# A change to a kernel

A Trainium2 kernel in raw Bass. Each change is traced through the code before it is run; then its result is given, and at the end why.

## The inputs

From the reference program:

~~~python
kernel_name = 'mk_vit_tower_postln_d2_tok_img768_r4_66b065'
~~~

The reference program's inputs, by name, type and shape:

~~~text
x: float32 [32, 3, 84, 84]
L0_tok_conv_w: float32 [192, 3, 16, 16]
L0_tok_conv_b: float32 [192]
L0_tok_pos_table: float32 [1024, 192]
L0_attn_Wq: float32 [192, 48]
L0_attn_Wkv: float32 [192, 384]
L0_attn_Wproj: float32 [192, 192]
L0_attn_bproj: float32 [192]
L0_ffn_Wg: float32 [192, 8]
L0_ffn_W1: float32 [8, 192, 768]
L0_ffn_b1: float32 [8, 768]
L0_ffn_W2: float32 [8, 768, 192]
L0_ffn_b2: float32 [8, 192]
L1_attn_Wq: float32 [192, 384]
L1_attn_Wk: float32 [192, 384]
L1_attn_Wv: float32 [192, 192]
L1_attn_lambda_p: float32 [12, 1, 1]
L1_attn_Wo: float32 [192, 192]
L1_attn_bo: float32 [192]
L1_ffn_Wg: float32 [8, 192]
L1_ffn_bg: float32 [8]
L1_ffn_Wqkv: float32 [576, 192]
L1_ffn_bqkv: float32 [576]
L1_ffn_Wproj: float32 [192, 192]
L1_ffn_bproj: float32 [192]
L1_ffn_A: float32 [8, 16, 192]
L1_ffn_ba: float32 [8, 16]
L1_ffn_Bm: float32 [8, 576, 16]
L1_ffn_bb: float32 [8, 576]
~~~

## The kernel

This version passes the check below. Parts that the changes do not touch are left out, as marked.

~~~python
from contextlib import ExitStack
import concourse.bass as bass
from concourse import mybir
F32 = mybir.dt.float32
F32R = mybir.dt.float32r
BF16 = mybir.dt.bfloat16
I32 = mybir.dt.int32
ALU = mybir.AluOpType
ACT = mybir.ActivationFunctionType
AX = mybir.AxisListType
B, CIN, IMG, PATCH = 32, 3, 84, 16
SIDE = 32
NB = IMG // PATCH
N = NB * NB
T = B * N
C = 192
CA, CB = 128, C - 128
# ... lines 18 to 22 left out
IG = 4
G = B // IG
GT = IG * N
HALF = T // 2
# ... lines 27 to 37 left out
H0, D0 = 8, 24
HG0 = H0 // 2
CH = HG0 * D0
KV = 2 * C
WC = 256
# ... lines 43 to 47 left out
MOEC = [("tri", 128), ("every", 128), ("iota128", 128), ("ids", 3 * PICKS), ("thr", THR), ("before", (E + 1) * E), ("over", E),
        ("iota_blk", NBLK), ("spare_row", NBLK)]
EXACT = 3 * 128 + 3 * PICKS
W0A = [("wkv0", KV), ("wq0", 128), ("wp0", 2 * C), ("wg0", E)]
W0B = [("wkv0", KV), ("wq0", 128), ("wg0", E), ("b2", C)]
# ... lines 53 to 57 left out
def view(ap, dims):
    return bass.AP(tensor=ap.tensor, offset=ap.offset, ap=[list(ap.ap[0])] + [list(d) for d in dims])
def build(nc, io):
    with ExitStack() as ctx:
        def sb(name, shape, dt=F32, scope=ctx):
            return scope.enter_context(nc.sbuf_tensor(name, shape, dt))
        def sem(name):
            return ctx.enter_context(nc.semaphore(name))
        ps = ctx.enter_context(nc.psum_tensor("ps", [128, 8, 512], F32))
# ... lines 67 to 69 left out
        def col(pack, cols, name, r0=0, r1=None):
            at = 0
            for n, width in cols:
                if n == name:
                    return pack[r0:r1 if r1 else pack.shape[0], at:at + width]
                at += width
# ... lines 76 to 82 left out
        thresholds, before, over_base = (col(moec, MOEC, n) for n in ("thr", "before", "over"))
# ... lines 84 to 101 left out
        x_tok = sb("x_tok", [128, TT, C])
        h_tok = sb("h_tok", [128, TT, C])
        stats = sb("stats", [128, TT, 6])
        mv = sb("mv", [128, TT, 2])
        veps = sb("veps", [128, TT])
        rstd = sb("rstd", [128, TT])
        xa = sb("xa", [CA, TP])
        xb = sb("xb", [CB + 1, TP])
        xpa = sb("xpa", [CA, 32 * B])
        xpb = sb("xpb", [104, 32 * B])
        gate_w = sb("gate_w", [128, 8, G, E])
# ... lines 113 to 126 stand in the diff
        early.close()
        late = ExitStack()
        v_bd = sb("v_bd", [128, B, 3, 64], scope=late)
        p1 = sb("p1", [128, 2, 3, HQ, 32], scope=late)
        ob = sb("ob", [CB + 1, T], scope=late)
        hwT = sb("hwT", [128, 32 * B], scope=late)
        with ExitStack() as moe:
            sb("below_wqk", [128, 2624], scope=moe)
            wqk_hi = sb("wqk_hi", [128, 4 * C], F32R, scope=moe)
            wqk_lo = sb("wqk_lo", [128, 4 * C], F32R, scope=moe)
# ... lines 137 to 147 left out
        with ExitStack() as first:
# ... lines 149 to 151 left out
            wkv_hi = sb("wkv_hi", [128, 2, KV], F32R, scope=first)
            wkv_lo = sb("wkv_lo", [128, 2, KV], F32R, scope=first)
# ... lines 154 to 191 left out
        v_f = sb("v_f", [128, G, C])
        hw_tok = sb("hw_tok", [128, G, 128])
# ... lines 194 to 206 left out
        pool_set = sem("pool_set")
        vbd_zero = sem("vbd_zero")
        warm_set, pos_in = sem("warm_set"), sem("pos_in")
        pos_ready = sem("pos_ready")
        pat_high, pat_low = sem("pat_high"), sem("pat_low")
        chunk_done, conv_done = sem("chunk_done"), sem("conv_done")
        tail_copied, tail_summed = sem("tail_copied"), sem("tail_summed")
        x0_done = sem("x0_done")
        x0_high, x0_low, x0_tails = sem("x0_high"), sem("x0_low"), sem("x0_tails")
        wkv_high, wkv_low = sem("wkv_high"), sem("wkv_low")
# ... lines 217 to 223 stand in the diff
        s0_shifted, s0_exp = sem("s0_shifted"), sem("s0_exp")
        inv_ready, a0_ready, a0_last = sem("inv_ready"), sem("a0_ready"), sem("a0_last")
        a0T_ready, a0T_done = sem("a0T_ready"), sem("a0T_done")
        o0_ready, o0_act, o0_dve = sem("o0_ready"), sem("o0_act"), sem("o0_dve")
        proj_ready = sem("proj_ready")
        summed = sem("summed")
        veps_ready, rstd_ready = sem("veps_ready"), sem("rstd_ready")
        x_ready = sem("x_ready")
        dve_chain = sem("dve_chain")
        x_cast, x_split, x_twice = sem("x_cast"), sem("x_split"), sem("x_twice")
# ... lines 234 to 262 left out
        def spread(dst, src, j):
            whole = 512 // N
            cut = 512 - whole * N
            if j == 0:
                return [(view(dst[:, 0:1], [[32, whole], [1, N]]), view(src[:, 0:1], [[N, whole], [1, N]])),
                        (dst[:, 32 * whole:32 * whole + cut], src[:, whole * N:512])]
            rest = N - cut
            return [(dst[:, 32 * whole + cut:32 * whole + N], src[:, 0:rest]),
                    (view(dst[:, 32 * (whole + 1):32 * (whole + 1) + 1], [[32, B - whole - 1], [1, N]]),
                     view(src[:, rest:rest + 1], [[N, B - whole - 1], [1, N]]))]
        def dense(x):
            return x.rearrange("p (b n) -> p b n", n=N)
        def unpadded(x):
            return view(x[:, 0:1], [[32, B], [1, N]])
# ... lines 277 to 283 left out
        def images(x, n):
            return view(x[:, 32 * HALF_IMG * n:32 * HALF_IMG * n + 1], [[32, HALF_IMG], [1, N]])
# ... lines 286 to 294 left out
            return j + sum(b < j for b in B2_AFTER)
        Y_ENDS = {y_uses(j): (ys_done, j + 1) for j in range(NBLK)} | {y_uses(j) + 1: (b2_done, p + 1) for j, p in B2_AFTER.items()}
        def queries_out(quad, n):
            par, a = quad // 2, quad % 2
            rr = slice(32 * quad, 32 * quad + 32)
            return (q0[rr, par, a, 8 * n:8 * n + 8, :],
                    view(ps[rr, 6 + n, N * par:N * par + 1], [[2 * N, 8], [1, N]]))
        def slotted(x, n):
            return view(x[:, 16 * B * n:16 * B * n + 1], [[32, B // 2], [1, N]])
# ... lines 304 to 310 stand in the diff
                n0 = (rr - 2 * h * N) % 4
                count = len(range(n0, 2 * N, 4))
                src = ps[32 * h:32 * h + D0, O0_BANK[half], n0:n0 + 1]
                at = 2 * HALF * half + (2 * h * N + n0) // 4
                dst = o0[32 * rr:32 * rr + D0, at:at + 1]
                pairs.append((view(dst, [[16 * N, 2], [2 * N, B // 4], [1, count]]),
                              view(src, [[512, 2], [2 * N, B // 4], [4, count]])))
# ... lines 318 to 325 stand in the diff
        def _(sp):
            def load(dst, src, s):
                sp.dma_start(dst, src).then_inc(s, 16)
                return 16
            for k in range(KCH):
                load(pat[:, k, :], io["pat"][128 * k:128 * k + 128, :], patch_in[k])
                if k == 1:
                    load(pos_t[:, :, :], io["pos_t"].rearrange("p (s n) -> p s n", s=2), pos_in)
            load(w0a[:, :], io["w0a"], w0_in)
# ... lines 335 to 347 left out
            for p in range(PAIRS):
# ... lines 349 to 351 left out
                load(io["x_rows"][128 * t0:128 * t0 + n * (t1 - t0), :].rearrange("(t p) c -> p t c", p=n), x_tok[0:n, t0:t1, :], rows_out)
# ... lines 353 to 360 left out
            for p in range(PAIRS):
                t0, t1 = 2 * p, min(2 * p + 2, TT)
                n = rows(t0)
                for k in range(TOPK):
                    r0 = T * k + 128 * t0
                    load(y2[0:n, t0:t1, k, :], io["y_rows"][r0:r0 + n * (t1 - t0), :].rearrange("(t p) c -> p t c", p=n), y2_in[p])
            for t in range(TT):
                sp.wait_ge(x_ready, 3 * TT + t + 1)
                load(io["out"][128 * t:128 * t + rows(t), :], x_tok[0:rows(t), t, :], out_sent)
            sp.wait_ge(out_sent, 16 * TT)
        @block.gpsimd
        def _(pool):
            count = {}
            def fill(ap, value, s):
                pool.memset(ap, value).then_inc(s, 1)
                count[s] = count.get(s, 0) + 1
                pool.wait_ge(s, count[s])
            fill(xpb[:, :], 0.0, pool_set)
            fill(xpb[CB:CB + 1, :], 1.0, pool_set)
# ... lines 380 to 386 stand in the diff
            fill(xa[:, T:TP], 0.0, pool_set)
            fill(xb[0:CB, T:TP], 0.0, pool_set)
            fill(mv[:, :, :], 1.0, pool_set)
            fill(neg_half[:, :], -0.5, pool_set)
            fill(xb[CB:CB + 1, :], 1.0, pool_set)
            pool.wait_ge(wkv_high, 3)
            pool.tensor_tensor(wkv_lo[:, 0, :], wkv0a, wkv_hi[:, 0, :].bitcast(F32), ALU.subtract).then_inc(wkv_low, 1)
            pool.wait_ge(wkv_low, 1)
            pool.tensor_tensor(wkv_lo[0:CB, 1, :], wkv0b, wkv_hi[0:CB, 1, :].bitcast(F32), ALU.subtract).then_inc(wkv_low, 1)
            pool.wait_ge(wkv_low, 2)
            pool.tensor_tensor(wkv_lo[CB:128, 1, :], wkv0b, wkv_hi[0:CB, 1, :].bitcast(F32), ALU.subtract).then_inc(wkv_low, 1)
            pool.wait_ge(wkv_low, 3)
            def low_first(n):
                pool.wait_ge(x0_done, 2 * n + 2)
                pool.wait_ge(x0_high, 2 * n + 2)
                pool.tensor_tensor(slotted(x0_tail[CB:128], n), dense_half(xpb[0:CB], n), slotted(x0_tail[0:CB], n).bitcast(F32), ALU.subtract).then_inc(x0_tails, 1)
# ... lines 403 to 405 left out
            for r in range(3):
                pool.wait_ge(inv_ready, r + 1)
                wait(pool, a0T_ready, r - 1)
                for gg in range(2):
                    out, part, inv = weighted0(r, gg)
                    ins = pool.tensor_tensor(out, part, inv, ALU.mult)
                ins.then_inc(a0_ready, 1)
                pool.wait_ge(a0_ready, r + 1)
            def rsqrt(layer):
                for pair in range(PAIRS):
                    ts = slice(2 * pair, min(2 * pair + 2, TT))
# ... lines 417 to 420 left out
            fill(xgb[CB:CB + 1, :, :], 1.0, vbd_zero)
            pool.wait_ge(proj_ready, TT)
            fill(v_bd[:, :, :, :], 0.0, vbd_zero)
            fill(p1[:, :, :, :, N:32], 0.0, vbd_zero)
            fill(ob[CB:CB + 1, :], 1.0, vbd_zero)
            fill(hwT[:, :], 0.0, vbd_zero)
            fill(lam[:, :, :, :], 1.0, vbd_zero)
            fill(xpa[:, :], 0.0, vbd_zero)
            fill(xpb[0:CB, :], 0.0, vbd_zero)
            def split_wqk():
                pool.wait_ge(wqk_cast, 2)
                pool.tensor_tensor(wqk_lo[:, :], wqk1a, wqk_hi[:, :].bitcast(F32), ALU.subtract).then_inc(wqk_split, 1)
                pool.wait_ge(wqk_split, 1)
                pool.tensor_tensor(wqk_tail[CB:128, :], wqk1b, wqk_tail[0:CB, :].bitcast(F32), ALU.subtract).then_inc(wqk_split, 1)
# ... lines 435 to 456 left out
            fill(qT[:, :, :, HALF:HALF + 8], 0.0, vbd_zero)
            fill(xt_lo[CB:128, :].bitcast(F32), 0.0, vbd_zero)
            rsqrt(1)
            def low_parts(n):
# ... lines 461 to 465 left out
                pool.tensor_tensor(tokens(x_lo, n), images(xpa, n), tokens(x_hi, n).bitcast(F32), ALU.subtract).then_inc(x_split, 1)
                pool.wait_ge(x_cast, 3 * n + 2)
                pool.tensor_tensor(tokens(xt_lo[0:CB], n), images(xpb[0:CB], n), tokens(xt_hi[0:CB], n).bitcast(F32), ALU.subtract).then_inc(x_split, 1)
            def place_values(call, n, first, last):
                pool.wait_ge(v_flat, 4 * call + 2 * n + 2)
                if call:
                    pool.wait_ge(o1_ready, G)
                pool.wait_ge(x_split, 2 * n + 2)
                for k in range(first, last):
                    i, h = k // HQ, k % HQ
                    src = view(v_f[32 * i:32 * i + 32, 4 * n, 16 * h:16 * h + 1], [[C, 4], [64, 3], [1, 16]])
                    dst = view(v_bd[32 * h:32 * h + 32, 4 * n * IG + i, 0, 16 * h:16 * h + 1], [[IG * C, 4], [64, 3], [1, 16]])
# ... lines 478 to 493 left out
            add_sets(2)
            pool.wait_ge(p1_ready, 3)
            place_values(0, 1, 4, 10)
            add_sets(3)
            pool.wait_ge(p1_ready, 4)
            place_values(0, 1, 10, 16)
            for g in range(4, G):
                add_sets(g)
            rsqrt(2)
# ... lines 503 to 509 stand in the diff
        @block.tensor
        def _(pe):
            def keep_busy(bank, n, width=128):
                for _ in range(n):
                    pe.matmul(ps[:, bank, 0:width], ident, w1a[:, 0:width] if width > 128 else ident, start=True, stop=True)
            def to_channels(layer, first, tiles):
                for t in tiles:
                    n = rows(t)
                    at = 128 * (t % 4)
# ... lines 519 to 527 left out
                    pe.transpose(ps[:, first + t // 4, at:at + n], x_tok[0:n, t, 0:CA], ident[0:n, 0:n])
                    pe.transpose(ps[0:CB, first + 2 + t // 4, at:at + n], x_tok[0:n, t, CA:C], ident[0:n, 0:n]).then_inc(xT_ready, 1)
# ... lines 530 to 534 left out
            for k in range(KCH):
                hi, lo = pat_hi[:, k % 2, :], pat_lo[:, k % 2, :]
                first, final = k == 0, k == KCH - 1
                for n in range(2):
                    tok = slice(WC + HALF * n, WC + HALF * n + HALF)
                    pe.wait_ge(pat_high, 3 * k + n + 2)
                    pe.matmul(ps[:, n, 0:HALF], hi[:, 0:CA], hi[:, tok], start=first, stop=False)
                pe.wait_ge(pat_low, 4 * k + 2)
                for n in range(2):
                    tok = slice(WC + HALF * n, WC + HALF * n + HALF)
                    pe.matmul(ps[:, n, 0:HALF], lo[:, 0:CA], hi[:, tok], start=False, stop=False)
                    pe.matmul(ps[:, 2 + n, 0:HALF], hi[:, CA:WC], hi[:, tok], start=first, stop=False)
                for n in range(2):
                    tok = slice(CA + HALF * n, CA + HALF * n + HALF)
                    pe.wait_ge(pat_low, 4 * k + n + 3)
                    pe.matmul(ps[:, n, 0:HALF], hi[:, 0:CA], lo[:, tok], start=False, stop=final)
                    mm = pe.matmul(ps[:, 2 + n, 0:HALF], hi[:, CA:WC], lo[:, tok], start=False, stop=final)
# ... lines 552 to 555 left out
            def queries(n):
                tok = slice(HALF * n, HALF * n + HALF)
                pe.wait_ge(x0_done, 2 * n + 2)
                pe.matmul(ps[:, 6 + n, 0:HALF], wq0a, xpa[:, tok], start=True, stop=False)
                pe.matmul(ps[:, 6 + n, 0:HALF], wq0b, xpb[0:CB + 1, tok], start=False, stop=True).then_inc(q0_ready, 1)
            def keys_values(g):
                out = ps[:, 4 + g % 2, 0:KV]
                if g == 0:
                    pe.wait_ge(wkv_low, 3)
                if g % 4 == 0:
# ... lines 566 to 571 stand in the diff
                    pe.wait_ge(x0_low, g // 4 + 1)
                pe.matmul(out, padded(x0_lo, g), wkv_hi[:, 0, :], start=False, stop=False)
                if g % 4 == 0:
                    pe.wait_ge(x0_tails, g // 4 + 1)
                pe.matmul(out, padded(x0_tail, g), wkv_hi[:, 1, :], start=False, stop=False)
# ... lines 577 to 590 stand in the diff
                    pe.wait_ge(a0_ready, r + 1)
# ... lines 592 to 597 stand in the diff
                                      a0[:, r % 2, j // 2, 2 * (j % 2):2 * (j % 2) + 2, :, :], ident)
                mm.then_inc(a0T_ready, 1)
            def by_queries(r):
                pe.wait_ge(a0T_done, r + 1)
                if r == 0:
                    pe.wait_ge(q0_act, 2)
                    pe.wait_ge(q0_dve, 2)
                if r == 2:
                    pe.wait_ge(s0_shifted, 4)
                for j in range(4):
# ... lines 608 to 611 left out
            def residual(t):
                n, cols = rows(t), slice(128 * t, 128 * t + rows(t))
                out = tok_bank(2, t)
                pe.matmul(out[:, 0:CA], xpa[:, cols], ident, start=(t % 2 == 0), stop=False, skip_group_check=True)
                pe.matmul(out[:, CA:C], xpb[0:CB + 1, cols], ident[0:CB + 1, 0:CB], start=False, stop=False, skip_group_check=True)
            def project0(t):
                n = rows(t)
                for s in range(2):
                    mm = pe.matmul(tok_bank(2, t), view(o0[:, 256 * t + s:256 * t + s + 1], [[2, n]]), wp0[:, s, :],
                                   start=False, stop=(s == 1), skip_group_check=True)
                mm.then_inc(proj_ready, 1)
            pe.wait_ge(w0_in, 32)
            pe.wait_ge(pool_set, PREP)
# ... lines 625 to 647 stand in the diff
            pe.wait_ge(s0_shifted, 4)
            for t in range(4):
                residual(t)
            turn_a0(2)
            by_queries(2)
            turn_a0(3)
            by_queries(3)
            pe.wait_ge(a0T_done, 4)
            for t in range(4, TT):
                residual(t)
# ... lines 658 to 662 left out
            def turn_pair(p):
                if p == 0:
                    keep_busy(1, 2)
                for t in range(2 * p, min(2 * p + 2, TT)):
                    n, at = rows(t), 128 * (t % 2)
                    pe.wait_ge(x_ready, t + 1)
                    pe.transpose(ps[:, X_BANK[p], at:at + n], x_tok[0:n, t, 0:CA], ident[0:n, 0:n])
                    mm = pe.transpose(ps[:, X_BANK[p], 256 + at:256 + at + n], x_tok[0:n, t, CB:C], ident[0:n, 0:n])
# ... lines 671 to 673 left out
            def logits(p):
                pe.wait_ge(xab_done, p + 1)
                for t in range(2 * p, min(2 * p + 2, TT)):
                    cols = slice(128 * t, 128 * t + 128)
# ... lines 678 to 689 left out
            for t in range(TT - 1):
                pe.matmul(ps[:, 5, E * (t + 1):E * (TT + 1)].rearrange("p (t e) -> p t e", e=E), every, view(pick_mask[:, t, :], [[0, TT - t], [1, E]]),
# ... lines 692 to 762 left out
            def scores(call, g, slots):
                if g >= 2:
                    pe.wait_ge(s1_shifted, G * call + g - 1)
                for bank, slot, row, stack in slots:
                    for i in range(IG):
                        tok = GT * g + N * i
                        keys = k_bd[row:row + 64, stack, :, tok:tok + N]
                        at = tok - HALF * (g // 4)
                        mm = pe.matmul(ps[32 * i:32 * i + 32, 2 * (g % 2) + bank, 4 * N * slot:4 * N * slot + 4 * N],
                                       qT[row:row + 64, stack, g // 4, at:at + 32], keys, start=True, stop=True)
                mm.then_inc(s1_ready, 1)
            def turn(call, g):
                n = G * call + g
# ... lines 776 to 781 left out
            def times_v(call, g):
                n = G * call + g
# ... lines 784 to 788 left out
                for b in range(3):
                    for i in range(IG):
                        rr = 64 * (b % 2)
                        at = (128 if b == 2 else 0) + N * i
                        mm = pe.matmul(ps[rr:rr + 64, 5, at:at + N], v_bd[:, IG * g + i, b, :],
                                       p1T[:, g % 2, b, 32 * i:32 * i + N], start=True, stop=True)
                mm.then_inc(o1_ready, 1)
            def project(call, t, wa, wb):
                pe.wait_ge(o1_done, G * call + last_group(t) + 1)
                if t >= 4 and t % 2 == 0:
                    pe.wait_ge(summed, PAIRS * (1 + call) + t // 2 - 1)
                cols = slice(128 * t, 128 * t + rows(t))
# ... lines 801 to 803 left out
            def late_steps(call, slots, wa, wb):
                for step in range(4, G + 3):
                    if step < G + 2:
                        keep_busy(2 * (step % 2), 1, 384)
                    if step < G:
# ... lines 809 to 811 left out
                    if step <= G + 1:
# ... lines 813 to 817 left out
                for t in range(TT):
                    if last_group(t) + 4 > G + 2:
# ... lines 820 to 828 left out
            def split_job(n, job):
                kind, stack = QK_ORDER[job]
                at = (2 * C if kind == "k" else 0) + 128 * stack
                cols, tok = slice(at, at + 128), slice(n * HALF, n * HALF + HALF)
# ... lines 833 to 835 left out
                pe.matmul(out, wqk_hi[:, cols], x_hi[:, tok], start=True, stop=False)
                pe.matmul(out, wqk_lo[:, cols], x_hi[:, tok], start=False, stop=False)
                pe.matmul(out, wqk_tail[:, cols], xt_hi[:, tok], start=False, stop=False)
                if job == 0:
                    pe.wait_ge(x_split, 2 * n + 2)
                pe.matmul(out, wqk_hi[:, cols], x_lo[:, tok], start=False, stop=False)
                pe.matmul(out, wqk_tail[:, cols], xt_lo[:, tok], start=False, stop=True).then_inc(qk_ready, 1)
# ... lines 843 to 886 left out
            adapters(range(4, G)).then_inc(logits_ready, 1)
# ... lines 888 to 946 left out
        def _(act):
            def copy(out, in_):
                return act.activation(out, in_, ACT.Copy)
            def channels_out(layer, first):
                for j in range(2):
                    act.wait_ge(xT_ready, TURN[layer] * TT + (4 if j == 0 else TT))
                    outs = spread(xpa, ps[:, first + j, :], j)
                    for out, in_ in outs:
                        ins = copy(out, in_)
                    ins.then_inc(xa_done, 1)
            for k in range(KCH):
# ... lines 958 to 961 left out
                copy(hi[:, 0:C], pat[:, k, 0:C]).then_inc(pat_high, 1)
                for n in range(2):
                    copy(hi[:, WC + HALF * n:WC + HALF * n + HALF], pat[:, k, C + HALF * n:C + HALF * n + HALF]).then_inc(pat_high, 1)
            act.wait_ge(w0_in, 32)
            copy(wkv_hi[:, 0, :], wkv0a).then_inc(wkv_high, 1)
            copy(wkv_hi[0:CB, 1, :], wkv0b).then_inc(wkv_high, 1)
            copy(wkv_hi[CB:128, 1, :], wkv0b).then_inc(wkv_high, 1)
            def tail_out(n):
                act.wait_ge(conv_done, n + 1)
                copy(xpb[0:CB, HALF * n:HALF * n + HALF], ps[CB:128, 2 + n, 0:HALF]).then_inc(tail_copied, 1)
            def x0_heads(n):
                act.wait_ge(x0_done, 2 * n + 1)
                copy(slotted(x0_hi, n), dense_half(xpa, n)).then_inc(x0_high, 1)
            def x0_ends(n):
                act.wait_ge(x0_done, 2 * n + 2)
# ... lines 977 to 983 stand in the diff
                    ins = copy(*queries_out(quad, n))
                ins.then_inc(q0_act, 1)
            def exp0(r):
                act.wait_ge(s0_shifted, r + 1)
                act.activation(e0[:, r % 2], s0[:, r % 2], ACT.Exp, scale=D0 ** -0.5).then_inc(s0_exp, 1)
            def a0T_out(r):
                act.wait_ge(a0T_ready, r + 1)
                copy(a0T[:, 4 * r:4 * r + 4, :], ps[:, 4 + r % 2, :]).then_inc(a0T_done, 1)
            def o0_out(half):
                act.wait_ge(o0_ready, half + 1)
                for h in (2, 3):
                    for out, in_ in reorder(h, half):
                        ins = copy(out, in_)
                ins.then_inc(o0_act, 1)
            act.wait_ge(pool_set, PREP)
            tail_out(0)
            x0_heads(0)
            tail_out(1)
            x0_ends(0)
            x0_heads(1)
            x0_ends(1)
            q0_out(0)
# ... lines 1006 to 1014 stand in the diff
            a0T_out(1)
            exp0(3)
            a0T_out(2)
            o0_out(0)
            a0T_out(3)
            o0_out(1)
            act.wait_ge(moec_in, 16)
            copy(moec_h[:, :], moec[:, 0:EXACT]).then_inc(moec_cast, 1)
            for p in range(PAIRS):
                c0, n = 256 * p, min(256, T - 256 * p)
                act.wait_ge(x_turned, p + 1)
                copy(xa[:, c0:c0 + n], ps[:, X_BANK[p], 0:n])
                copy(xb[0:CB, c0:c0 + n], ps[CB:128, X_BANK[p], 256:256 + n]).then_inc(xab_done, 1)
# ... lines 1028 to 1032 left out
            copy(wqk_hi[:, :], wqk1a).then_inc(wqk_cast, 1)
            copy(wqk_tail[0:CB, :], wqk1b).then_inc(wqk_cast, 1)
            act.wait_ge(gT_ready, 1)
            copy(gatesT[:, 0:512], ps[0:E, 0, 0:512])
            copy(gatesT[:, 512:T], ps[0:E, 1, 0:T - 512]).then_inc(gT_done, 1)
            for j in range(NBLK):
# ... lines 1039 to 1041 left out
                z = view(ps[:, z_bank(j), 0:1], [[1, HID]])
# ... lines 1043 to 1045 left out
            def channels_out_half(first, last):
# ... lines 1047 to 1050 left out
                for out, in_ in spread(xpa, ps[:, first, :], 0):
                    ins = copy(out, in_)
                ins.then_inc(ch_act, 1)
                for out, in_ in spread(xpb[0:CB], ps[0:CB, first + 2, :], 0):
                    ins = copy(out, in_)
                ins.then_inc(ch_act, 1)
            def high_parts(n):
                if n == 0:
                    act.wait_ge(ch_act, 2)
                copy(tokens(x_hi, n), images(xpa, n)).then_inc(x_cast, 1)
                copy(tokens(xt_hi[0:CB], n), images(xpb[0:CB], n)).then_inc(x_cast, 1)
                copy(tokens(xt_hi[CB:128], n), images(xpb[0:CB], n)).then_inc(x_cast, 1)
            def values_out(call, n):
# ... lines 1064 to 1066 left out
                for k in range(2):
                    g = 4 * n + 2 * k
                    copy(v_f[:, g:g + 2, :], ps[:, V_BANKS[call][n][k], :].rearrange("p (g c) -> p g c", g=2)[:, :, 0:C]).then_inc(v_flat, 1)
            def queries_done(stack, n, src):
                copy(qT[:, stack, n, 0:HALF], src).then_inc(qk_act, 1)
# ... lines 1072 to 1075 left out
            def exp_out(call, g):
                act.wait_ge(s1_shifted, G * call + g + 1)
# ... lines 1078 to 1081 left out
            def p1T_out(call, g):
                act.wait_ge(p1T_ready, G * call + g + 1)
                if g >= 2 or call:
                    act.wait_ge(o1_ready, G * call + g - 1)
                copy(p1T[:, g % 2, :, :], ps[:, 4, 0:384]).then_inc(p1T_done, 1)
            def o_out(call, g):
                act.wait_ge(o1_ready, G * call + g + 1)
                copy(oa[:, GT * g:GT * g + GT], ps[:, 5, 0:GT])
                copy(ob[0:CB, GT * g:GT * g + GT], ps[0:CB, 5, 128:128 + GT]).then_inc(o1_done, 1)
            def late_steps(call):
                for step in range(4, G + 3):
                    if step < G:
                        exp_out(call, step)
                    if step <= G + 1:
# ... lines 1096 to 1129 left out
            for out, in_ in spread(xpa, ps[:, 1, :], 1):
                ins = copy(out, in_)
            ins.then_inc(ch_act, 1)
            gate_exp(1, G)
            def adapted_out(n):
                act.wait_ge(hwT_ready, n + 1)
                copy(hwT[:, 512 * n:512 * n + 512], ps[:, 7, :]).then_inc(hw_done, 1)
            adapted_out(0)
            adapted_out(1)
            def product_out(n, job):
# ... lines 1140 to 1146 left out
                else:
                    copy(qT[0:64, stack, n, 0:HALF], ps[64:128, FF_BANKS[n][job], 0:HALF])
# ... lines 1149 to 1165 left out
        def _(dve):
            links = [0]
            def link(ins):
                links[0] += 1
                ins.then_inc(dve_chain, 1)
                dve.wait_ge(dve_chain, links[0])
            def over(ap, n):
                return bass.AP(tensor=ap.tensor, offset=ap.offset, ap=[list(d) for d in ap.ap] + [[0, n]])
            dve.memset(warm[:, :], 0.0).then_inc(warm_set, 1)
            for k in range(KCH):
# ... lines 1176 to 1179 left out
                dve.tensor_tensor(lo[:, 0:CA], pat[:, k, 0:CA], hi[:, 0:CA].bitcast(F32), ALU.subtract).then_inc(pat_low, 1)
                dve.tensor_tensor(hi[:, C:WC], pat[:, k, CA:C], hi[:, CA:C].bitcast(F32), ALU.subtract).then_inc(pat_low, 1)
                for n in range(2):
                    dve.wait_ge(pat_high, 3 * k + n + 2)
                    dve.tensor_tensor(lo[:, CA + HALF * n:CA + HALF * n + HALF], pat[:, k, C + HALF * n:C + HALF * n + HALF],
                                      hi[:, WC + HALF * n:WC + HALF * n + HALF].bitcast(F32), ALU.subtract).then_inc(pat_low, 1)
# ... lines 1186 to 1189 left out
            def low0(n):
                dve.wait_ge(x0_done, 2 * n + 1)
                dve.wait_ge(x0_high, 2 * n + 1)
                dve.tensor_tensor(slotted(x0_lo, n), dense_half(xpa, n), slotted(x0_hi, n).bitcast(F32), ALU.subtract).then_inc(x0_low, 1)
            def x0_out(n):
                tok = slice(HALF * n, HALF * n + HALF)
                dense0 = lambda x: x.rearrange("p (b t) -> p b t", t=N)
                again = lambda m, s: view(pos[0:m, s, 0:1], [[0, B // 2], [1, N]])
                dve.wait_ge(conv_done, n + 1)
                dve.tensor_tensor(dense0(xpa[:, tok]), dense0(ps[:, n, 0:HALF]), again(CA, 0), ALU.add).then_inc(x0_done, 1)
# ... lines 1200 to 1202 left out
                dve.tensor_tensor(dense0(xpb[0:CB, tok]), dense0(xpb[0:CB, tok]), again(CB, 1), ALU.add).then_inc(tail_summed, 1)
                dve.wait_ge(tail_summed, n + 1)
                dve.tensor_tensor(xpb[0:CB, tok], xpb[0:CB, tok], ps[0:CB, 2 + n, 0:HALF], ALU.add).then_inc(x0_done, 1)
                if n:
                    low0(1)
            dve.wait_ge(pos_ready, 2)
            dve.wait_ge(pool_set, PREP)
            x0_out(0)
            x0_out(1)
            def q0_out(n):
                dve.wait_ge(q0_ready, n + 1)
                for quad in (1, 3):
                    ins = dve.tensor_copy(*queries_out(quad, n))
# ... lines 1216 to 1226 stand in the diff
                ins = dve.reciprocal(st0[:, 2 + r % 2, :], st0[:, 1, :])
                if r < 3:
                    ins.then_inc(inv_ready, 1)
                    return
                link(ins)
                dve.wait_ge(a0T_ready, r - 1)
                for gg in range(2):
# ... lines 1234 to 1247 stand in the diff
                for j in range(2):
                    dve.wait_ge(xT_ready, TURN[layer] * TT + (4 if j == 0 else TT))
                    n = 512 if j == 0 else T - 512
                    outs = spread(xpb[0:CB], ps[0:CB, first + 2 + j, :], j)
                    for out, in_ in outs:
                        ins = dve.tensor_copy(out, in_)
                    ins.then_inc(xb_done, 1)
            for half in range(2):
                dve.wait_ge(o0_ready, half + 1)
                for h in (0, 1):
# ... lines 1258 to 1260 left out
            def stats_of(layer, pair, first, res):
                t0, t1 = 2 * pair, min(2 * pair + 2, TT)
                n = rows(t0)
                if layer == 1:
                    dve.wait_ge(y2_in[pair], 16 * TOPK)
                    for t in range(t0, t1):
                        ins = dve.scalar_tensor_tensor(h_tok[0:n, t, :], y2[0:n, t, 0, :], pick_at[0:n, 1, t:t + 1], res[0:n, t, :], ALU.mult, ALU.add)
                    ins.then_inc(y2_half, 1)
                    dve.wait_ge(y2_half, pair + 1)
                    for t in range(t0, t1):
                        ins = dve.scalar_tensor_tensor(h_tok[0:n, t, :], y2[0:n, t, 1, :], pick_at[0:n, 1, TT + t:TT + t + 1], h_tok[0:n, t, :], ALU.mult, ALU.add)
# ... lines 1272 to 1274 left out
                else:
                    dve.wait_ge(proj_ready, (layer - (layer > 1)) * TT + t1)
                    dve.tensor_tensor(h_tok[0:n, t0:t1, :], ps[0:n, first, 0:(t1 - t0) * C].rearrange("p (t c) -> p t c", c=C),
# ... lines 1278 to 1280 left out
                for t in range(t0, t1):
                    ins = dve.bn_stats(stats[0:n, t, :], tok_bank(2, t) if layer == 0 else h_tok[0:n, t, :])
# ... lines 1283 to 1287 left out
            def normalized(layer, pair):
                dve.wait_ge(rstd_ready, PAIRS * layer + pair + 1)
                for t in range(2 * pair, min(2 * pair + 2, TT)):
                    n = rows(t)
                    h = tok_bank(2, t) if layer == 0 else h_tok[0:n, t, :]
                    dve.tensor_scalar(x_tok[0:n, t, :], h, mv[0:n, t, 0:1], rstd[0:n, t:t + 1],
                                      ALU.subtract, ALU.mult).then_inc(x_ready, 1)
# ... lines 1295 to 1300 left out
            layernorm(0, [2, 3, 4, 5], x_tok)
            def gating(n, factor, src):
                tiles = TT if n == 0 else G
                W = lambda k: gate_w[:, k, 0:tiles, :]
                S = lambda k: gate_s[:, k, 0:tiles]
                grid = view(iota8[:, 0:1], [[0, tiles], [1, E]])
# ... lines 1307 to 1309 left out
                else:
                    for g0, k in ((0, 3), (3, 3), (6, 2)):
                        ins = dve.tensor_copy(gate_w[:, 0, g0:g0 + k, :], view(adapter_out(g0)[:, 128:129], [[128 + E, k], [1, E]]))
                    ins.then_inc(logits_read, 1)
                dve.wait_ge(logits_read, n + 1)
                link(dve.tensor_reduce(S(0), W(0), AX.X, ALU.max))
                dve.tensor_tensor(W(1), W(0), over(S(0), E), ALU.subtract).then_inc(shift_ready, 1)
                for pick in range(2):
                    src, top, hot = W(0) if pick == 0 else W(5), S(pick), W(3 + pick)
                    if pick:
                        link(dve.scalar_tensor_tensor(W(5), W(3), -3.0e38, W(0), ALU.mult, ALU.add))
                        link(dve.tensor_reduce(S(1), W(5), AX.X, ALU.max))
                    link(dve.tensor_tensor(W(6), src, over(top, E), ALU.is_equal))
                    link(dve.tensor_tensor(W(7), W(6), grid, ALU.mult))
                    link(dve.tensor_reduce(S(2 + pick), W(7), AX.X, ALU.min))
                    link(dve.tensor_tensor(hot, grid, over(S(2 + pick), E), ALU.is_equal))
# ... lines 1326 to 1329 left out
                link(dve.tensor_reduce(S(4), W(2), AX.X, ALU.add))
                link(dve.reciprocal(S(5), S(4)))
                link(dve.tensor_tensor(W(7), W(2), over(S(5), E), ALU.mult))
# ... lines 1333 to 1338 left out
            link(dve.tensor_tensor(over_cmp[:, :].rearrange("p (e m) -> p e m", m=THR), over(totals, THR), view(thresholds, [[0, E], [1, THR]]), ALU.is_gt))
            link(dve.tensor_reduce(over_count[:, :], over_cmp[:, :].rearrange("p (e m) -> p e m", m=THR), AX.X, ALU.add))
            link(dve.tensor_tensor(over_part[:, :, :], view(over_count[:, :], [[0, E + 1], [1, E]]), before.rearrange("p (i n) -> p i n", i=E + 1), ALU.mult))
            link(dve.tensor_reduce(over_at[:, :], over_part[:, :, :], AX.X, ALU.add))
            link(dve.scalar_tensor_tensor(over_to[:, :], over_at[:, 0:E], 128.0, over_base, ALU.mult, ALU.add))
            link(dve.scalar_tensor_tensor(places[:, 0], rank, 128.0, view(over_to[:, :], [[0, TT], [1, E]]), ALU.is_ge, ALU.mult))
            link(dve.tensor_tensor(places[:, 1], rank, places[:, 0], ALU.add))
            link(dve.tensor_tensor(picked[:, :, :, :], hot, view(places[:, 1, 0, 0:1], [[0, TOPK], [1, TT * E]]).rearrange("p k (t e) -> p k t e", e=E), ALU.mult))
            link(dve.tensor_reduce(pick_at[:, 0, :].rearrange("p (k t) -> p k t", k=TOPK), picked[:, :, :, :], AX.X, ALU.add))
# ... lines 1348 to 1352 left out
            link(dve.tensor_tensor(in_blk[:, :, :], over(slots[:, 1, :], NBLK), view(iota_blk, [[0, PICKS], [1, NBLK]]), ALU.is_equal))
            dve.tensor_tensor(blk_ids[:, :, :, :], over(in_blk[:, :, :], 3), view(ids, [[3, PICKS], [0, NBLK], [1, 3]]), ALU.mult)
            for k in range(TOPK):
                part = slice(TT * k, TT * k + TT)
                dve.tensor_tensor(in_row[:, part, :], over(slot_row[:, part], 128), view(iota128, [[0, TT], [1, 128]]), ALU.is_equal).then_inc(onehot_ready, 1)
            link(dve.tensor_tensor(picked[:, :, :, :], hot, view(gates[:, 0, 0:1], [[0, TOPK], [1, TT * E]]).rearrange("p k (t e) -> p k t e", e=E), ALU.mult))
            dve.tensor_reduce(pick_at[:, 1, :].rearrange("p (k t) -> p k t", k=TOPK), picked[:, :, :, :], AX.X, ALU.add)
# ... lines 1360 to 1366 left out
            link(dve.tensor_tensor(blk_cmp[:, :, :], view(over_at[:, 1:E + 1], [[0, NDYN], [1, E]]), over(iota_blk[:, E:NBLK], E), ALU.is_le))
            link(dve.tensor_reduce(blk_sum[:, :], blk_cmp[:, :, :], AX.X, ALU.add))
# ... lines 1369 to 1378 left out
            for j in range(NBLK):
# ... lines 1380 to 1386 left out
                if j in B2_AFTER:
# ... lines 1388 to 1391 left out
                    dve.tensor_tensor(x_tok[0:n, t0:t1, :], ps[0:n, Y_BANK[(use + 1) % 2], 0:(t1 - t0) * C].rearrange("p (t c) -> p t c", c=C),
                                      x_tok[0:n, t0:t1, :], ALU.add).then_inc(b2_done, 1)
            layernorm(1, [0, 1, 2, 3], x_tok)
            def keys_out(bank, stack, n):
                src = ps[:, bank, 0:HALF]
                dve.tensor_tensor(k_bd[:, stack, :, n * HALF:n * HALF + HALF], view(src, [[0, HQ], [1, HALF]]),
                                  over(head_mask1[:, :], HALF), ALU.mult).then_inc(qk_dve, 1)
# ... lines 1399 to 1413 left out
            def attention(call, two_sets):
                def shift(g):
                    n = G * call + g
                    dve.wait_ge(s1_ready, n + 1)
                    first = 2 * (g % 2)
                    if two_sets:
                        parts = [(0, 24, view(ps[:, first, 0:1], [[512, 2], [N, 12], [1, N]]))]
                    else:
                        parts = [(0, 8, view(ps[:, first, 0:1], [[N, 8], [1, N]])), (8, 12, view(ps[:, first + 1, 0:1], [[N, 4], [1, N]]))]
                    for a, b, src in parts:
# ... lines 1424 to 1430 left out
                        link(dve.tensor_reduce(top2, src, AX.X, ALU.max))
                        ins = dve.tensor_tensor(s, src, over(top2, N), ALU.subtract)
                    ins.then_inc(s1_shifted, 1)
                def norm(g):
                    n = G * call + g
# ... lines 1436 to 1438 left out
                    total, inv, coef = (st1[:, g % 2, j, 0:k] for j in (1, 2, 3))
                    link(dve.tensor_reduce(total, e, AX.X, ALU.add))
                    link(dve.reciprocal(inv, total))
                    p = p1[:, g % 2]
                    if two_sets:
                        link(dve.tensor_tensor(coef, inv, lam[:, :, :, :].rearrange("p a b c -> p (a b c)"), ALU.mult))
                        dve.tensor_tensor(e, e, over(coef, N), ALU.mult).then_inc(e_scaled, 1)
                    else:
                        dve.wait_ge(p1T_ready, n - 1)
                        dve.tensor_tensor(view(p[:, 0, 0, 0:1], [[256, 2], [32, HQ], [1, N]]),
                                          e[:, 0:8].rearrange("p (a b) m -> p a b m", a=2),
                                          over(inv[:, 0:8].rearrange("p (a b) -> p a b", a=2), N), ALU.mult)
                        dve.tensor_tensor(p[:, 1, :, 0:N], e[:, 8:12], over(inv[:, 8:12], N), ALU.mult).then_inc(p1_ready, 1)
                for step in range(G + 1):
                    if step < G:
# ... lines 1454 to 1457 left out
            layernorm(2, PROJ_BANKS, x_tok)
# ... lines 1459 to 1463 left out
            def adapt(n):
                dve.wait_ge(gates_ready, 2)
                for g0, k in [(0, 3), (3, 1)] if n == 0 else [(4, 2), (6, 2)]:
                    src = view(adapter_out(g0)[:, 0:1], [[128 + E, k], [R, E], [1, R]])
                    ins = dve.tensor_tensor(hw_tok[:, g0:g0 + k, :].rearrange("p g (e r) -> p g e r", r=R), src, over(gates[:, g0:g0 + k, :], R), ALU.mult)
# ... lines 1469 to 1479 left out
            layernorm(3, PROJ_BANKS, x_tok)
def kernel(**inputs):
# ... lines 1482 to 1487 left out
    tok = np.arange(T)
    row = np.arange(128)
    at = np.arange(NB) * SIDE // NB
    pos = a["L0_tok_pos_table"].reshape(SIDE, SIDE, C)[at][:, at].reshape(N, C)
# ... lines 1492 to 1505 left out
    wq0[:, :, :, :D0] = a["L0_attn_Wq"].reshape(C, 1, 2, D0)
    wp0 = np.zeros((4, 32, 2, C), np.float32)
    wp0[:, :D0] = a["L0_attn_Wproj"].reshape(2, 4, D0, C).transpose(1, 2, 0, 3)
    wp0[0, D0, 0] = a["L0_attn_bproj"]
# ... lines 1510 to 1532 left out
    moec = {
# ... lines 1534 to 1536 left out
        "over": everywhere(128 * (E - 1 - e_of)), "iota_blk": everywhere(blk - E),
# ... lines 1538 to 1545 left out
    for s, part in ((0, slice(0, CA)), (1, slice(CA, C))):
# ... lines 1547 to 1567 left out
~~~

## The check

Each version is built for the chip and then run in the instruction-level simulator with its race detector on. The run must end, and the outputs must be finite and agree with the reference within bounds. A version can fail by a data race, a semaphore race, a deadlock, NaN or inf, wrong values, a read of memory that it has not written, or a refusal by the build. The simulator fills memory that was never written with NaN and refuses most reads of bytes that still belong to an earlier tile.

## Change 1, to the kernel above

~~~diff
--- before.py
+++ after.py
@@ -113,14 +113,15 @@
         gate_s = sb("gate_s", [128, 6, G])
         gates = sb("gates", [128, G, E])
         gatesT = sb("gatesT", [E, T])
+        s0 = view(h_tok[:, 0, 0:1], [[16 * D0, 2], [D0, 16], [1, D0]])
+        e0 = view(x_tok[:, 0, 0:1], [[16 * D0, 2], [D0, 16], [1, D0]])
         early = ExitStack()
-        kv0 = sb("kv0", [128, G, 2 * H0, 32], scope=early)
+        k0 = sb("k0", [128, G, H0, 32], scope=early)
+        v0 = sb("v0", [128, 4, H0, IG, D0], scope=early)
         q0 = sb("q0", [128, 2, 2, B // 2, N], scope=early)
         st0 = sb("st0", [128, 4, 16], scope=early)
         a0 = sb("a0", [128, 2, 2, IG, 2, 32], scope=early)
         o0 = sb("o0", [128, 2 * T], scope=early)
-        s0 = sb("s0", [128, 2, 16, D0], scope=early)
-        e0 = sb("e0", [128, 2, 16, D0], scope=early)
         a0T = sb("a0T", [128, 16, 128], scope=early)
         pat_hi = sb("pat_hi", [128, 2, WC + T], F32R, scope=early)
         pat_lo = sb("pat_lo", [128, 2, CA + T], F32R, scope=early)
@@ -217,7 +218,7 @@
         xT_ready = sem("xT_ready")
         xa_done, xb_done = sem("xa_done"), sem("xb_done")
         kv_ready = sem("kv_ready")
-        kv_act = sem("kv_act")
+        kv_act, kv_dve = sem("kv_act"), sem("kv_dve")
         q0_ready = sem("q0_ready")
         q0_act, q0_dve = sem("q0_act"), sem("q0_dve")
         s0_ready, s0_act, s0_dve = sem("s0_ready"), sem("s0_act"), sem("s0_dve")
@@ -304,7 +305,10 @@
         def dense_half(x, n):
             return view(x[:, HALF * n:HALF * n + 1], [[N, B // 2], [1, N]])
         def round_of(r):
-            return view(ps[:, 0, 96 * r:96 * r + 1], [[512, IG], [D0, 4], [1, D0]])
+            return ps[:, r, 0:16 * D0].rearrange("p (k e) -> p k e", e=D0)
+        def values0(g, i):
+            return (v0[32 * i:32 * i + 32, g % 4, :, i, :],
+                    ps[32 * i:32 * i + 32, 4 + g % 2, C:KV].rearrange("p (h e) -> p h e", e=D0))
         def reorder(h, half):
             pairs = []
             for rr in range(4):
@@ -318,8 +322,8 @@
             return pairs
         O0_BANK = [6, 0]
         def weighted0(r, gg):
-            inv = st0[:, 2 + r % 2, :].rearrange("p (i g a) -> p g i a", i=IG, g=2)[:, gg]
-            return (a0[:, r % 2, gg, :, :, 0:D0], e0[:, r % 2].rearrange("p (i g a) e -> p g i a e", i=IG, g=2)[:, gg],
+            inv = st0[:, 2 + r % 2, :].rearrange("p (g a i) -> p g i a", i=IG, g=2)[:, gg]
+            return (a0[:, r % 2, gg, :, :, 0:D0], e0[:, r % 2].rearrange("p (g a i) e -> p g i a e", i=IG, g=2)[:, gg],
                     bass.AP(tensor=inv.tensor, offset=inv.offset, ap=[list(d) for d in inv.ap] + [[0, D0]]))
         block = ctx.enter_context(nc.Block())
         @block.sync
@@ -380,7 +384,8 @@
             fill(x0_hi[:, :].bitcast(F32), 0.0, pool_set)
             fill(x0_lo[:, :].bitcast(F32), 0.0, pool_set)
             fill(x0_tail[:, :].bitcast(F32), 0.0, pool_set)
-            fill(kv0[:, :, 0:H0, D0:32], 0.0, pool_set)
+            fill(k0[:, :, :, D0:32], 0.0, pool_set)
+            fill(v0[:, :, :, :, :], 0.0, pool_set)
             fill(q0[:, :, :, :, :], 0.0, pool_set)
             fill(a0[:, :, :, :, :, D0:32], 0.0, pool_set)
             fill(o0[:, :], 1.0, pool_set)
@@ -503,7 +508,7 @@
             place_values(1, 0, 0, 16)
             place_values(1, 1, 0, 16)
             rsqrt(3)
-        PREP = 14
+        PREP = 15
         PROJ_BANKS = [6, 7, 6, 7]
         def last_group(t):
             return (128 * t + rows(t) - 1) // GT
@@ -566,6 +571,7 @@
                     pe.wait_ge(x0_high, g // 2 + 2)
                 if g >= 2:
                     pe.wait_ge(kv_act, g - 1)
+                    pe.wait_ge(kv_dve, g - 1)
                 pe.matmul(out, padded(x0_hi, g), wkv_hi[:, 0, :], start=True, stop=False)
                 pe.matmul(out, padded(x0_hi, g), wkv_lo[:, 0, :], start=False, stop=False)
                 if g % 4 == 0:
@@ -577,14 +583,12 @@
                 pe.matmul(out, padded(x0_tail, g), wkv_lo[:, 1, :], start=False, stop=True).then_inc(kv_ready, 1)
             def keys_by_values(g):
                 pe.wait_ge(kv_act, g + 1)
-                if g and g % 2 == 0:
-                    pe.wait_ge(s0_shifted, g // 2)
+                pe.wait_ge(kv_dve, g + 1)
                 for a in range(2):
+                    at = IG * D0 * (2 * (g % 2) + a)
                     for h in range(HG0):
-                        for i in range(IG):
-                            tok = slice(32 * i, 32 * i + N)
-                            mm = pe.matmul(ps[32 * h:32 * h + 32, i, 48 * g + D0 * a:48 * g + D0 * a + D0],
-                                           kv0[tok, g, HG0 * a + h, :], kv0[tok, g, H0 + HG0 * a + h, 0:D0], start=True, stop=True)
+                        mm = pe.matmul(ps[32 * h:32 * h + 32, g // 2, at:at + IG * D0], k0[:, g, HG0 * a + h, :],
+                                       v0[:, g % 4, HG0 * a + h, :, :], start=True, stop=True)
                 mm.then_inc(s0_ready, 1)
             def turn_a0(r):
                 if r < 3:
@@ -592,6 +596,7 @@
                 else:
                     pe.wait_ge(a0_last, 1)
                 pe.wait_ge(kv_act, G)
+                pe.wait_ge(kv_dve, G)
                 wait(pe, a0T_done, r - 1)
                 for j in range(4):
                     mm = pe.transpose(ps[:, 4 + r % 2, 128 * j:128 * j + 128],
@@ -625,23 +630,14 @@
             queries(0)
             keys_values(0)
             keys_values(1)
-            keys_by_values(0)
-            keys_values(2)
-            keys_by_values(1)
-            keys_values(3)
-            keys_values(4)
-            keys_by_values(2)
-            keys_values(5)
-            keys_by_values(3)
-            keys_values(6)
-            keys_values(7)
-            keys_by_values(4)
-            keys_by_values(5)
+            for g in range(G - 2):
+                keys_by_values(g)
+                keys_values(g + 2)
+            keys_by_values(G - 2)
             queries(1)
+            keys_by_values(G - 1)
             pe.wait_ge(const_in, 16)
             turn_a0(0)
-            keys_by_values(6)
-            keys_by_values(7)
             by_queries(0)
             turn_a0(1)
             by_queries(1)
@@ -977,7 +973,11 @@
                 copy(slotted(x0_tail[0:CB], n), dense_half(xpb[0:CB], n)).then_inc(x0_high, 1)
             def kv_out(g):
                 act.wait_ge(kv_ready, g + 1)
-                copy(kv0[:, g, :, 0:D0], ps[:, 4 + g % 2, 0:KV].rearrange("p (h e) -> p h e", e=D0)).then_inc(kv_act, 1)
+                if g >= 4:
+                    act.wait_ge(s0_ready, g - 3)
+                copy(*values0(g, 0))
+                copy(*values0(g, 1))
+                copy(k0[:, g, :, 0:D0], ps[:, 4 + g % 2, 0:C].rearrange("p (h e) -> p h e", e=D0)).then_inc(kv_act, 1)
             def q0_out(n):
                 act.wait_ge(q0_ready, n + 1)
                 for quad in (0, 2):
@@ -1006,9 +1006,11 @@
             for g in range(4):
                 kv_out(g)
             exp0(0)
-            for g in range(4, G):
-                kv_out(g)
+            kv_out(4)
+            kv_out(5)
             exp0(1)
+            kv_out(6)
+            kv_out(7)
             q0_out(1)
             a0T_out(0)
             exp0(2)
@@ -1216,11 +1218,10 @@
                 ins.then_inc(q0_dve, 1)
             def shift0(r):
                 dve.wait_ge(s0_ready, 2 * r + 2)
-                link(dve.tensor_reduce(st0[:, 0, :].rearrange("p (i k) -> p i k", i=IG), round_of(r), AX.X, ALU.max))
+                link(dve.tensor_reduce(st0[:, 0, :], round_of(r), AX.X, ALU.max))
                 if r >= 2:
                     dve.wait_ge(s0_exp, r - 1)
-                dve.tensor_tensor(s0[:, r % 2].rearrange("p (i k) e -> p i k e", i=IG), round_of(r),
-                                  over(st0[:, 0, :].rearrange("p (i k) -> p i k", i=IG), D0), ALU.subtract).then_inc(s0_shifted, 1)
+                dve.tensor_tensor(s0[:, r % 2], round_of(r), over(st0[:, 0, :], D0), ALU.subtract).then_inc(s0_shifted, 1)
             def norm0(r):
                 dve.wait_ge(s0_exp, r + 1)
                 link(dve.tensor_reduce(st0[:, 1, :], e0[:, r % 2], AX.X, ALU.add))
@@ -1234,14 +1235,27 @@
                     out, part, inv = weighted0(r, gg)
                     ins = dve.tensor_tensor(out, part, inv, ALU.mult)
                 ins.then_inc(a0_last, 1)
+            def kv_out(g):
+                dve.wait_ge(kv_ready, g + 1)
+                if g >= 4:
+                    dve.wait_ge(s0_ready, g - 3)
+                dve.tensor_copy(*values0(g, 2))
+                dve.tensor_copy(*values0(g, 3)).then_inc(kv_dve, 1)
             q0_out(0)
+            for g in range(3):
+                kv_out(g)
             shift0(0)
+            kv_out(3)
+            kv_out(4)
             norm0(0)
             shift0(1)
+            kv_out(5)
+            kv_out(6)
             norm0(1)
+            shift0(2)
+            kv_out(7)
+            norm0(2)
             q0_out(1)
-            shift0(2)
-            norm0(2)
             shift0(3)
             norm0(3)
             def channels_out(layer, first):
~~~

### Trace

1. The diff, hunk by hunk.
   - Allocation: `kv0`, `s0`, `e0` go. `k0` [128,8,8,32] and `v0` [128,4,8,4,24] come, and `s0`/`e0` become views of `h_tok`/`x_tok`.
   - Semaphores: `kv_dve` is new.
   - Helpers: `round_of` reads one bank, `values0` is new, and `weighted0` uses order (g a i).
   - Pool: the `k0` and `v0` fills replace one fill, and PREP goes from 14 to 15.
   - PE: `keys_values` and `turn_a0` also wait on `kv_dve`. `keys_by_values` is one matmul per (a,h) into bank g//2, and the call order changes.
   - ACT: `kv_out` copies values i=0,1 and then the keys. `exp0(1)` moves.
   - DVE: `shift0` is simplified, `kv_out` copies i=2,3, and the call order changes.

2. Space and aliasing. The replaced early tensors took 4096+768+768 = 5632 floats. The new ones take 2048+3072 = 5120, so the early region shrinks. The views span 768 floats of the rows of `h_tok` and `x_tok`, which are TT*192 = 1344 long. Later early tensors move: `o0` grows from its base by 1024 floats, and `a0T` moves down by 512. The visible late fills (`v_bd`, `p1`, `ob`, `hwT`) follow `pool.wait_ge(proj_ready, TT)`, after the last use of `o0` and `a0T`. The offsets in `first` are left out and are not guessed.

3. Could layer 0 overwrite `s0`/`e0` too early? `normalized(0, …)` writes `x_tok` after `proj_ready` and `rstd_ready`. Pool's last read of `e0` (r=2) precedes `a0_ready` 3, then `turn_a0(2)`, the projection and `proj_ready`. DVE's own r=3 read precedes `a0_last`, then `turn_a0(3)`, the projection and `proj_ready`. The first printed `h_tok` write is in layer 1, long after `s0_exp` 4. Layer 0 takes its input from `tok_bank`. The aliasing is ordered.

4. Fill count. The old fills are `xpb` twice, three x0 buffers, `kv0`, `q0`, `a0`, `o0`, `xa`, `xb`, `mv`, `neg_half` and the `xb` ones row, which is 14. One more gives 15, equal to PREP. ACT, DVE and PE all wait for it before touching `k0` or `v0`.

5. Contents. `values0(g,i)` writes [32,8,24] into partitions 32i, column block i. Everything off the diagonal stays zero from the fill, including on reuse, because a slot's diagonal is the same for every g. Rows 25..31 of each image come from `padded` x0 columns, which were zero-filled, so their keys and values are 0 and finite. `k0` columns 24..31 are filled with 0. The matmul sums 128 tokens and yields [32, 4*24 = 96], each image apart.

6. Layout. `at` = 96*(2*(g%2)+a), giving 0, 96, 192, 288, and the end is 384 = 16*D0, inside one bank. The column index is ((g,a,i),e). `round_of` gives k = (g a i), and `weighted0` unpacks (g a i) into (i,a) for `a0`. `inv` uses the same order. The shapes [128,4,2,24] agree. Every matmul is a single start/stop group, so bits cleared by a neighbour lose nothing.

7. PSUM bank reuse. Could `keys_by_values(0)` or (2) overwrite conv results in banks 0..3? It waits `kv_act` ≥ 1, and ACT reaches `kv_out(0)` only after `x0_ends(1)`, which waits `x0_done` 4. Both DVE conv reads are finished, and ACT's tail copies are earlier on ACT. The removed `s0_shifted` wait protected shared banks. Now g=2,3 write bank 1 while `shift0(0)` reads bank 0, and g=6,7 write bank 3. Residuals in banks 2,3 follow `s0_shifted` 4, and bank 0 is reused by `by_queries(2)` after the same wait. `turn_a0` takes banks 4,5 after both kv counts reach 8.

8. `v0` slots. g=4 uses slot 0 and waits `s0_ready` 1, which is `keys_by_values(0)` complete. g=7 waits 4. Both engines carry the wait. PE's last-matmul increment suffices, since the Trainium skill's TensorE page states that matmuls complete in program order.

9. Deadlock, first trips. PE issues kv0 and kv1, then kbv0 needs act/dve 1. kv2 needs 1, kbv1 needs 2, kv3 needs 2, kbv2 needs 3, all supplied by DVE's `range(3)` and ACT's `range(4)`. `shift0(0)` needs `s0_ready` 2, which is met. Then kv4 needs 3, and DVE copies 3 and 4. ACT `exp0(0)` follows `s0_shifted` 1, so `norm0(0)` proceeds.

10. Middle and last trips. `shift0(1)` needs kbv3, which needs counts of 4: met. kbv4 needs 5 and kv6 needs 5: met. DVE copies 5 and 6, and ACT finishes 5 and then `exp0(1)` on `s0_shifted` 2. `shift0(2)` needs kbv5 with counts 6: met. kv7 needs 6, kbv6 needs 7, and queries(1) has no new wait. DVE `kv_out(7)` precedes `norm0(2)`, so kbv7 gets 8. `norm0(2)` needs `exp0(2)`, which follows `a0T_out(0)`, which needs only `turn_a0(0)`. `q0_out(1)` on DVE then frees `by_queries(0)`. `turn_a0(1)`, `a0T_out(1)`, `exp0(3)` and `norm0(3)` follow. There is no cycle.

11. Reuse of `e0`, `s0` and `st0`. `exp0(2)` rewrites `e0` slot 0 after `a0T_ready` 1, which implies `a0_ready` 1. `shift0(2)` rewrites `s0` slot 0 after `s0_exp` 1. `norm0(2)` rewrites `st0` row 2 after `s0_exp` 3, past Pool's r=0 read. All are ordered.

12. Semaphore `kv_dve` has one incrementer, DVE, in order, with monotone waits. Each increment sits on the second copy of a FIFO engine.

13. Bank sharing. Do ACT and DVE read bank 4+g%2 together? ACT copies quadrants 0 and 1, then the `k0` copy reads all 128 partitions. DVE reads quadrants 2 and 3. Nothing orders the `k0` copy against DVE's two copies. The Trainium skill's PSUM page says that even a ScalarE read with a VectorE read in one bank and quadrant collides on silicon. The first two ACT copies run over the same span as the DVE copies, which keeps them apart when both start together, but this is timing and not an order. Both are reads, so no bytes can differ by order. Whether the check reports this pair is not settled by the printed code.

14. Weighing. Values, slots, counts and the wait graph close. The one open fault is the unordered read pair in banks 4 and 5, which would appear as B if bank conflicts between two readers are reported. Otherwise the riskiest new access is the `v0` slot rewrite at g≥4, closed by `wait_ge(s0_ready, g - 3)`. A pass is the somewhat likelier forecast.

Verdict before the run: it passes the check (chance of passing: 60 in 100).

### Result

The version failed with a data race.

~~~text
PsumBankConflict: PSUM bank conflict (core 0): Activation READ(ps) and the earlier DVE READ(ps) both use PSUM bank 4, partitions 64-95, and nothing orders them: the earlier instruction is DVE instruction #38 and engine Activation is only synchronized with DVE instructions through #34.
Prior Instruction I-3255 : DVE TensorCopy wait:S[kv_ready]>=1 out=[dt.float32@v0_set+196656:[[3072, 32], [96, 8], [1, 24]]] in=[dt.float32@ps_set+264384:[[4096, 32], [1, 192]]] 
Current Instruction I-2801 : ACT Activation out=[dt.float32@k0_set:[[2048, 128], [32, 8], [1, 24]]] in=[dt.float32@ps_set+2048:[[4096, 128], [1, 192]], 0, 1, 0] func=ActivationFunctionType.Copy  update:S[kv_act]++1
~~~

## Trying a fix

Step 13 found it. DVE #38 is `values0(0, 2)` and reads bank 4, partitions 64-95; the `k0` copy of `kv_out` on ACT reads all 128, synchronized only through #34. That copy needs `kv_dve` at `g + 1`, which orders it for both banks and every `g`.

~~~diff
--- before.py
+++ after.py
@@ -978,4 +978,5 @@
                 copy(*values0(g, 0))
                 copy(*values0(g, 1))
+                act.wait_ge(kv_dve, g + 1)
                 copy(k0[:, g, :, 0:D0], ps[:, 4 + g % 2, 0:C].rearrange("p (h e) -> p h e", e=D0)).then_inc(kv_act, 1)
             def q0_out(n):
~~~

The full-height read now follows both DVE reads of the same g, while the earlier ACT copies stay in quadrants 0 and 1. PE's `kv_act` wait orders the bank's next use. The new risk is deadlock: `kv_out(3)` on ACT needs `shift0(0)`, fed by counts of 2; `exp0(0)` needs count 4, `exp0(1)` count 6, each supplied earlier on DVE. No cycle appears. Shifted addresses in left-out allocations may still hide a second fault. Chance of passing: 80 in 100.

The patched version passed the check.

The run confirms that `act.wait_ge(kv_dve, g + 1)` removes the report, and the check finds no deadlock and no second fault; the patched version was not run on a chip. The patch cures the fault. It gives up the overlap of ACT's `k0` copy with DVE's two copies, also in quadrants 0 and 1, which DVE does not read. The `k0` copy in ACT's `kv_out(3)` now stands behind DVE's `shift0(0)`. The other parts of the change stay.

## Why change 1 failed

The unit that decides is bank and 32-partition quadrant, two reads included; disjoint columns do not separate them. The simulator's verdict and the Trainium skill's PSUM page agree, and that page measured `PSUM_COLLISION` and mostly wrong data for such a ScalarE and VectorE pair, so on a chip the kernel risks that error and wrong values whenever the reads overlap in time. Before the change ACT alone emptied banks 4 and 5 here, with one copy into `kv0`.

The trace in hindsight. Step 13 found the exact pair and then talked it down. Its line "Both are reads, so no bytes can differ by order" is false for PSUM: the page it had just cited reports colliding readers receiving wrong data. It also leaned on the claim that "The first two ACT copies run over the same span as the DVE copies". Nothing supports that: for g=3 DVE's `kv_out(3)` sits behind `shift0(0)`, while ACT in the failing version needs no such step first.

Step 14 then weighed this as an open question and forecast a pass. The check's list does not name PSUM bank conflicts, but it names data races and the check runs a race detector. The unordered overlap in quadrants 2 and 3 was enough before the run to count the pair as a fault.

Step 2's "`o0` grows" is wrong: its shape is unchanged. It starts 1024 floats later, since 5120 replaces 4096 ahead of it.

To carry over. When the evacuation of one PSUM bank is split between ScalarE and VectorE, list the partition quadrants that each copy reads, and count a quadrant read by both as a fault where no wait or chain of waits orders the two copies, even for reads of disjoint columns.
